# Building the node table in two halves: one-hot storage, the three-way split of x moved to other engines, two table stores, and first edge loads hoisted

A Trainium2 kernel in raw Bass, reviewed for correctness before it was run.

## The reference

~~~python
import numpy as np
import jax
import jax.numpy as jnp
def _softmax(x, axis=-1):
    return jax.nn.softmax(x, axis=axis)
def _gelu(x):
    return jax.nn.gelu(x, approximate=True)
def _silu(x):
    return jax.nn.silu(x)
def _sigmoid(x):
    return jax.nn.sigmoid(x)
def _layernorm(x, axis=-1, eps=1e-05):
    m = jnp.mean(x, axis=axis, keepdims=True)
    v = jnp.var(x, axis=axis, keepdims=True)
    return (x - m) / jnp.sqrt(v + eps)
def _scatter_add(tgt, idx, src, axis=0):
    return tgt.at[idx].add(src)
def _segment_sum(src, seg, n):
    return jax.ops.segment_sum(src, seg, n)
kernel_name = 'mk_gnn_resnorm_d1_gnn_r8_c46abb'
def setup_inputs(seed: int=0):
    np.random.seed(seed)
    _w = jnp.asarray
    def _rec_inputs():
        import jax
        import jax.numpy as jnp
        _gk = jax.random.key(seed)
        x = -0.0007083 + 1.001 * jax.random.normal(jax.random.fold_in(_gk, 1), (6250, 48), jnp.float32)
        _s = jax.random.randint(jax.random.fold_in(_gk, 2), (100000,), 0, 6250, jnp.int32)
        _d = jax.random.randint(jax.random.fold_in(_gk, 3), (100000,), 0, 6250, jnp.int32)
        _loop = jnp.arange(6250, dtype=jnp.int32)
        src = jnp.concatenate([_s, _d, _loop])
        dst = jnp.concatenate([_d, _s, _loop])
        _o = jnp.argsort(dst, stable=True)
        src = src[_o]
        dst = dst[_o]
        edge_attr_40 = jax.random.uniform(jax.random.fold_in(_gk, 12), (206250, 40), jnp.float32, 0.0, 1)
        edge_weight = jax.random.uniform(jax.random.fold_in(_gk, 14), (206250,), jnp.float32, 0.0, 6.99999)
        node_type_119 = jax.random.randint(jax.random.fold_in(_gk, 15), (6250,), 0, 119, jnp.int32)
        node_vec = jax.random.uniform(jax.random.fold_in(_gk, 16), (6250,), jnp.float32, 0.0, 1.49999)
        return (x, src, dst, edge_attr_40, edge_weight, node_type_119, node_vec)
    x, src, dst, edge_attr_40, edge_weight, node_type_119, node_vec = _rec_inputs()
    def _L0_gnn_setup():
        import jax, jax.numpy as jnp
        import numpy as np
        CUTOFF = 6.0
        LN_EPS = 1e-05
        key = jax.random.key(seed)
        ks = jax.random.split(key, 16)
        N, E, H, R, NEL, G = (6250, 100000, 48, 40, 119, 32)
        inp = {'h': jax.random.normal(ks[0], (N, H), jnp.float32), 'edge_index': jax.random.randint(ks[1], (2, E), 0, N, jnp.int64), 'edge_attr': jax.random.uniform(ks[2], (E, R), jnp.float32), 'distances': jax.random.uniform(ks[3], (E,), jnp.float32) * 7.0, 'atom_z': jax.random.randint(ks[4], (N,), 0, NEL, jnp.int64), 'node_mult': jax.random.uniform(ks[5], (N,), jnp.float32) + 0.5, 'batch': jnp.zeros((N,), jnp.int64), 'W1': jax.random.normal(ks[6], (H, R), jnp.float32) / np.sqrt(R), 'b1': jax.random.normal(ks[7], (H,), jnp.float32) * 0.01, 'W2': jax.random.normal(ks[8], (H, H), jnp.float32) / np.sqrt(H), 'b2': jax.random.normal(ks[9], (H,), jnp.float32) * 0.01, 'emb': jax.random.normal(ks[10], (NEL, G), jnp.float32) * 0.01, 'adaptW': jax.random.normal(ks[11], (G, G), jnp.float32) * 0.01, 'gamma': jnp.ones((H,), jnp.float32), 'beta': jnp.zeros((H,), jnp.float32)}
        return inp
    _L0_gnn_all = _L0_gnn_setup()
    _L0_gnn_in = {k: v for k, v in _L0_gnn_all.items() if k in ('W1', 'b1', 'W2', 'b2', 'emb', 'adaptW', 'gamma', 'beta')}
    del _L0_gnn_all
    return {'x': x, 'src': src, 'dst': dst, 'edge_attr_40': edge_attr_40, 'edge_weight': edge_weight, 'node_type_119': node_type_119, 'node_vec': node_vec, 'L0_gnn_W1': _L0_gnn_in['W1'], 'L0_gnn_b1': _L0_gnn_in['b1'], 'L0_gnn_W2': _L0_gnn_in['W2'], 'L0_gnn_b2': _L0_gnn_in['b2'], 'L0_gnn_emb': _L0_gnn_in['emb'], 'L0_gnn_adaptW': _L0_gnn_in['adaptW'], 'L0_gnn_gamma': _L0_gnn_in['gamma'], 'L0_gnn_beta': _L0_gnn_in['beta']}
def reference(x, src, dst, edge_attr_40, edge_weight, node_type_119, node_vec, L0_gnn_W1, L0_gnn_b1, L0_gnn_W2, L0_gnn_b2, L0_gnn_emb, L0_gnn_adaptW, L0_gnn_gamma, L0_gnn_beta):
    import jax
    import jax.numpy as jnp
    def _L0_gnn_ref(h, edge_index, edge_attr, distances, atom_z, node_mult, batch, W1, b1, W2, b2, emb, adaptW, gamma, beta):
        import jax, jax.numpy as jnp
        import numpy as np
        CUTOFF = 6.0
        LN_EPS = 1e-05
        src, dst = (edge_index[0], edge_index[1])
        N = h.shape[0]
        gate = jax.nn.silu(edge_attr @ W1.T + b1) @ W2.T + b2
        ei = emb[atom_z[src]]
        ej = emb[atom_z[dst]]
        adapt_logit = jnp.sum(ei * (ej @ adaptW.T), axis=-1, keepdims=True)
        gate = gate + adapt_logit
        cw = jnp.where(distances < CUTOFF, 0.5 * (jnp.cos(jnp.pi * distances / CUTOFF) + 1.0), 0.0)
        mj = node_mult[dst]
        msg = gate * h[dst] * (cw * mj)[:, None]
        agg = jax.ops.segment_sum(msg, src, num_segments=N)
        tot = jax.ops.segment_sum(mj, src, num_segments=N)
        agg = agg / jnp.clip(tot, 1e-08, None)[:, None]
        x = h + agg
        mu = jnp.mean(x, axis=-1, keepdims=True)
        var = jnp.mean(jnp.square(x - mu), axis=-1, keepdims=True)
        return (x - mu) / jnp.sqrt(var + LN_EPS) * gamma + beta
    edge_index = jnp.stack([src, dst])
    batch0 = jnp.zeros((6250,), jnp.int32)
    x = _layernorm(x + _L0_gnn_ref(x, edge_index, edge_attr_40, edge_weight, node_type_119, node_vec, batch0, L0_gnn_W1, L0_gnn_b1, L0_gnn_W2, L0_gnn_b2, L0_gnn_emb, L0_gnn_adaptW, L0_gnn_gamma, L0_gnn_beta), axis=-1)
    return x
_drawn_inputs = setup_inputs
def setup_inputs(seed=0):
    import zlib
    import numpy as np
    out = dict(_drawn_inputs(seed))
    spreads = {'L0_gnn_gamma': (1.0, 0.2), 'L0_gnn_beta': (0.0, 0.1)}
    factors = {'edge_attr_40': 5.814,
     'edge_weight': 4.808,
     'node_vec': 6.237,
     'L0_gnn_W1': 3.434,
     'L0_gnn_b1': 64.0,
     'L0_gnn_W2': 3.268,
     'L0_gnn_b2': 200.0,
     'L0_gnn_emb': 64.0,
     'L0_gnn_adaptW': 64.0}
    for name, (base, spread) in spreads.items():
        noise = np.random.default_rng([zlib.crc32(name.encode()), seed]).standard_normal(out[name].shape)
        drawn = base * np.exp(spread * noise) if base else spread * noise
        out[name] = jnp.asarray(drawn.astype(out[name].dtype))
    for name, factor in factors.items():
        out[name] = (out[name] * factor).astype(out[name].dtype)
    return out
~~~

## The kernel before

This version passed the check below.

Parts that the change does not touch are left out, as marked.

~~~python
import math
from contextlib import ExitStack
import concourse.bass as bass
from concourse import mybir
N, H, R, NEL, GE = 6250, 48, 40, 119, 32
E = 206250
P = 128
NB = -(-N // P)
T = 8
G = -(-E // (P * T))
EP = G * P * T
C = G * T
TBL = H + 1 + NEL
MW = H + 1
PW = 3 * MW
REC = (PW + 1) // 2 + 1
NA, NBL = 7, 8
J = 16
ZB = 7
K3 = 8
CH = EP // (P * K3)
CSHIFT = (P * K3).bit_length() - 1
IB = 4
IP = -(-(CH + NB) // IB)
GB, GP = 2, G // 2
ZSHIFT, ZBIAS = 18, 64
ITEMS = IB * IP
S3 = 6
CUTOFF = 6.0
EPS = 1e-5
def build(nc, x, src, src_rows, dst_rows, weight, ea, z_nodes, z_row, mult_nodes,
          w1t, b1, w2t, b2, embt, adaptwt, gamma, beta, table, node_rows, sorted_rec, out):
    f32, bf16 = mybir.dt.float32, mybir.dt.bfloat16
    i32, u32 = mybir.dt.int32, mybir.dt.uint32
    ALU, ACT, AX = mybir.AluOpType, mybir.ActivationFunctionType, mybir.AxisListType
    ctx = ExitStack()
    with ctx:
        def sb(name, shape, dt):
            return ctx.enter_context(nc.sbuf_tensor(name, shape, dt))
        def sem(name):
            return ctx.enter_context(nc.semaphore(name))
        bank4 = ctx.enter_context(nc.psum_tensor("banks0_3", [P, 4 * 512], f32))
        bank = [bank4[:, 512 * i:512 * (i + 1)] for i in range(4)] +\
            [ctx.enter_context(nc.psum_tensor(f"bank{i}", [P, 512], f32)) for i in range(4, 8)]
# ... lines 45 to 47 left out
        dist = sb("dist", [P, C], f32)
        rows_b = sb("rows_b", [GP, GB, 2, P * T], bf16)
        own_row = sb("own_row", [GP, P * T], f32)
        cutw = sb("cutw", [P, C], f32)
        big1 = sb("big1", [P, NB * 3 * TBL // 2], f32)
        big2 = sb("big2", [P, 6464], f32)
        tb = big1[:, :].bitcast(bf16).rearrange("p (b k c) -> p b k c", k=3, c=TBL)
        iota_f = sb("iota_f", [P, P], f32)
# ... lines 56 to 107 left out
        dst_t = [sb(f"dst_t{u}", [P, T], u32) for u in range(2)]
        rec_t = [sb(f"rec_t{u}", [P, T, REC], f32) for u in range(2)]
        pos_t = [sb(f"pos_t{u}", [P, T], u32) for u in range(2)]
        eat_s = sb("eat_s", [2 * R, 512], f32)
# ... lines 112 to 118 left out
        adapt = sb("adapt", [P, T], f32)
        junk = big2[:, 0:T * NEL].rearrange("p (t c) -> p t c", c=NEL)
        wm = sb("wm", [P, T], f32)
        gate_s = sb("gate_s", [P, T, H], f32)
        wh_s = sb("wh_s", [P, T, H], f32)
        msg_s = sb("msg_s", [P, T, MW], f32)
        msg_r = sb("msg_r", [P, T, MW], f32)
        rec3 = [sb(f"rec3_{u}", [P, K3, REC], f32) for u in range(S3)]
        rel3 = [sb(f"rel3_{u}", [P, K3], f32) for u in range(2)]
        oh3_all = sb("oh3_all", [P, 2 * K3 * P], f32)
        oh3 = [oh3_all[:, u * K3 * P:(u + 1) * K3 * P].bitcast(bf16)[:, 0:K3 * P]
               .rearrange("p (t c) -> p t c", c=P) for u in range(2)]
        loc_g = oh3_all[0:GP, 0:GB * P * T].rearrange("p (b e) -> p b e", b=GB)
        part3 = [sb(f"part3_{u}", [P, PW], f32) for u in range(2)]
        gam = sb("gam", [P, H], f32)
        bet = sb("bet", [P, H], f32)
        stat = [sb(f"stat{i}", [P, NB], f32) for i in range(2)]
        oh_a = big1[:, 0:C * NA // 2].bitcast(bf16).rearrange("p (g a j) -> p g a j", a=NA, j=J)
        oh_b = big2[:, 0:C * NBL // 2].bitcast(bf16).rearrange("p (b c) -> p b c", b=NBL)
        dig_a, dig_b = (cutw[:, o:o + C // 2].bitcast(bf16) for o in (0, C // 2))
        work = sb("work", [P, NB * P], f32)
        zrow_i = work[0:NEL, :].bitcast(i32)
        WW, WO = T * 3 * TBL // 2, T * P // 2
        win_t = [work[:, u * WW:(u + 1) * WW].bitcast(bf16).rearrange("p (t c) -> p t c", t=T) for u in range(2)]
        oht = [work[:, 2 * WW + 2 * u * WO:2 * WW + 2 * (u + 1) * WO].bitcast(bf16)
               .rearrange("p (k e) -> p k e", k=2) for u in range(2)]
        dst_g, src_g = (big1[0:GP, 8192 + o:8192 + o + GB * P * T].bitcast(i32)
                        .rearrange("p (b e) -> p b e", b=GB) for o in (0, GB * P * T))
        row_t = [a[:, 0:P * T].bitcast(bf16) for a in (src_i, dist)]
        zoh = sb("zoh", [NEL, ZB * P], bf16)
        xm = big2[:, 0:NB * MW].rearrange("p (b c) -> p b c", c=MW)
        xm_r = big2[:, 2560:2560 + NB * MW].rearrange("p (b c) -> p b c", c=MW)
        SW = (NB + 1) * PW
        sums = big1[:, 0:SW].rearrange("p (b k c) -> p b k c", k=3, c=MW)
        xn = big1[:, SW:SW + NB * H].rearrange("p (b c) -> p b c", c=H)
        y1 = big1[:, SW + NB * H:SW + 2 * NB * H].rearrange("p (b c) -> p b c", c=H)
        rec_b = [a[:, :, :].bitcast(bf16)[:, :, 0:PW].rearrange("p t (k c) -> p t k c", k=3) for a in rec_t]
        y2 = big2[:, 0:NB * H].rearrange("p (b c) -> p b c", c=H)
        sq = big2[:, 2560:2560 + NB * H].rearrange("p (b c) -> p b c", c=H)
        names = """src_in dist_in consts_in z_in zrow_in x_in dstg_in srcg_in table_out row_table_out rows_b_ready
            pool_turn pool_step consts_ready dve_step hist_in hist_ready digits_ready base_psum base_read
            pt_psum pt_ready at_psum at_ready at3_ready zoh_ready rows_psum rows_ready xm_ready split_step split_ready
            zb_ready dist_clip cos_ready cut_half cutw_ready hilo_ready low_ready low_psum windows_ready
            hi_ready oht_ready place_psum place_picked place_f_ready place_i_ready pos_ready
            z_ready zs_ready base_moved eat_psum eat_ready
            hid_psum hid_ready gate_psum gate_ready win_psum win_read adapt_ready wm_ready wh_ready
            msg_ready part0_ready left_ready part1_ready rec_ready side_ready items_diag item_psum items_ready
            rel_ready oh3_ready part_psum part_ready part_added sums_zero xn_in gb_in
# ... lines 167 to 173 left out
        rec_out = [sem(f"rec_out{u}") for u in range(2)]
        rec3_in = [sem(f"rec3_in{u}") for u in range(S3)]
        block = ctx.enter_context(nc.Block())
        def over_last(ap, n):
# ... lines 178 to 180 left out
        win_bank = bank4[:, :].rearrange("p (k c) -> p k c", k=T // 2)[:, :, 0:2 * TBL]\
            .rearrange("p k (t c) -> p k t c", t=2)
        mlp_bank, gate_psum, place_psum = bank[4], bank[5], bank[7]
        gate_bank = gate_psum[:, 0:T * H].rearrange("p (t c) -> p t c", c=H)
        place_bank = place_psum[:, 0:T * NB].rearrange("p (t c) -> p t c", c=NB)
        count_bank = place_psum[:, T * NB:(T + 1) * NB]
        HALF = G // 2
        @block.sync
        def _(sp):
            sp.dma_start(src_i[:, :], src).then_inc(s["src_in"], 16)
            sp.dma_start(dst_g, dst_rows.rearrange("(g b p) t -> g b (p t)", b=GB, p=P).bitcast(i32))\
                .then_inc(s["dstg_in"], 16)
            sp.dma_start(src_g, src_rows.rearrange("(g b p) t -> g b (p t)", b=GB, p=P))\
                .then_inc(s["srcg_in"], 16)
            sp.dma_start(z_i[:, :], z_nodes).then_inc(s["z_in"], 16)
            sp.dma_start(mult_s[:, :], mult_nodes).then_inc(s["z_in"], 16)
            sp.dma_start(dist[:, :], weight).then_inc(s["dist_in"], 16)
            sp.dma_start(zrow_i, z_row.partition_broadcast(NEL)).then_inc(s["zrow_in"], 16)
            sp.wait_ge(s["hist_ready"], 1)
            sp.dma_start(xm[:, :, 0:H], x.rearrange("(b p) c -> p b c", p=P)).then_inc(s["x_in"], 16)
            sp.wait_ge(s["rows_b_ready"], GB)
            sp.dma_start(node_rows.rearrange("(g b) e -> g (b e)", b=GB),
                         rows_b[:, :, :, :].rearrange("g b k e -> g (b k e)")).then_inc(s["row_table_out"], 16)
            sp.wait_ge(s["rows_ready"], NB)
            sp.wait_ge(s["split_ready"], 1)
            sp.dma_start(table.rearrange("(b p) c -> p b c", p=P),
                         tb.rearrange("p b k c -> p b (k c)")).then_inc(s["table_out"], 16)
            sp.wait_ge(s["table_out"], 16)
            sp.wait_ge(s["row_table_out"], 16)
            sp.wait_ge(s["cutw_ready"], 1)
            def group(i, u, first, low):
                g = 2 * i + u
                if not first:
                    sp.wait_ge(s["eat_psum"], g - 1)
                sp.dma_start(ea_t[u][:, :], ea[bass.ds(g * P, P), :]).then_inc(ea_in[u], 16)
                if not first:
                    sp.wait_ge(s["oht_ready"], g - 1)
                sp.dma_start(row_t[u], node_rows[bass.ds(g, 1), :].rearrange("a e -> (a e)")
                             .partition_broadcast(P)).then_inc(row_in[u], 16)
                if low is not None:
                    if not first:
                        sp.wait_ge(s["win_psum"], g - 1)
                    sp.dma_start(win_t[u][:, 0, :], table[bass.ds(low, P), :]).then_inc(win_in[u], 16)
                else:
                    if not first:
                        sp.wait_ge(rows_in[u], P * i)
                    sp.dma_start(dst_t[u][:, :], dst_rows[bass.ds(g * P, P), :]).then_inc(idx_in[u], 16)
            def lows(i):
                return [sp.value_load(low_i[0:1, bass.ds(i + u * GP, 1)], min_val=0, max_val=(NB - 1) * P)
                        for u in range(2)]
            sp.wait_ge(s["windows_ready"], 2)
            fast = sp.value_load(windowed[0:1, 0:1], min_val=0, max_val=1)
            with sp.If(fast > 0):
                for u, low in enumerate(lows(0)):
                    group(0, u, True, low)
                with sp.Fori(1, HALF) as i:
                    for u, low in enumerate(lows(i)):
                        group(i, u, False, low)
            with sp.Else():
                for u in range(2):
                    group(0, u, True, None)
                with sp.Fori(1, HALF) as i:
                    for u in range(2):
                        group(i, u, False, None)
            sp.wait_ge(s["table_out"], 16)
            sp.dma_start(xn, x.rearrange("(b p) c -> p b c", p=P)).then_inc(s["xn_in"], 16)
            sp.wait_ge(s["items_ready"], 1)
            for u in range(2):
                sp.wait_ge(rec_out[u], 16 * T * HALF)
            def chunks(i):
                return [sp.value_load(item_chk[0:1, bass.ds(S3 * i + u, 1)], min_val=0, max_val=CH - 1)
                        for u in range(S3)]
            def chunk(i, u, first, c):
                j = S3 * i + u
                if not first:
                    sp.wait_ge(s["part_psum"], j - S3 + 1)
                sp.dma_start(rec3[u][:, :, :],
                             sorted_rec[bass.ds(c * (P * K3), P * K3), :]
                             .rearrange("(p t) c -> p t c", t=K3)).then_inc(rec3_in[u], 16)
            for u, c in enumerate(chunks(0)):
                chunk(0, u, True, c)
            with sp.Fori(1, ITEMS // S3) as i:
                for u, c in enumerate(chunks(i)):
                    chunk(i, u, False, c)
            sp.wait_ge(s["y_ready"], 1)
# ... lines 266 to 271 left out
        def _(pool):
# ... lines 273 to 280 left out
            iota(iota_b[:, :], [[1, P]], 0)
            iota(iota_p[:, :], [[0, 1]], 1)
            iota(row_i[:, :], [[0, 1]], 1)
            iota(under_f[:, :, :], [[-1, NBL], [1, NB + 1]], 0)
# ... lines 285 to 296 left out
                link(pool.affine_select(out=m[:, :], in_=m[:, :], compare_op=ALU.not_equal, fill=1.0,
                                        base=0, pattern=[[-1, P]], channel_multiplier=1))
            link(pool.affine_select(out=before_b[:, :], in_=before_b[:, :], compare_op=ALU.is_gt, fill=0.0,
                                    base=0, pattern=[[1, P]], channel_multiplier=-1))
            pool.memset(w1bd[:, :], 0.0).then_inc(s["consts_ready"], 1)
            pool.memset(w2bd[:, :], 0.0).then_inc(s["consts_ready"], 1)
            pool.wait_ge(s["x_in"], 16)
            pool.wait_ge(s["z_in"], 32)
            pool.wait_ge(s["digits_ready"], 1)
            pool.wait_ge(s["rows_b_ready"], GB)
            part = [tb[:, :, k, 0:MW] for k in range(3)]
            link(pool.tensor_copy(xm[:, :, H], mult_s[:, :]))
            link(pool.tensor_copy(part[0], xm))
            link(pool.tensor_tensor(xm_r, xm, part[0], ALU.subtract))
            link(pool.tensor_copy(part[1], xm_r))
            link(pool.tensor_tensor(xm_r, xm_r, part[1], ALU.subtract))
            pool.tensor_copy(part[2], xm_r).then_inc(s["split_ready"], 1)
            def gather(i, u):
                pool.wait_ge(idx_in[u], 16 * i + 16)
                pool.sem_inc(s["pool_turn"], 1)
                for t in range(T):
                    pool.indirect_dma_start(win_t[u][:, t, :], None, table,
                                            bass.IndirectOffsetOnAxis(ap=dst_t[u][:, t:t + 1], axis=0))\
                        .then_inc(rows_in[u], 16)
            def scatter(i, u):
# ... lines 322 to 324 left out
                pool.wait_ge(s["pos_ready"], g + 1)
                pool.sem_inc(s["pool_turn"], 1)
                for t in range(T):
                    pool.indirect_dma_start(sorted_rec, bass.IndirectOffsetOnAxis(ap=pos_t[u][:, t:t + 1], axis=0),
                                            rec_t[u][:, t, :], None).then_inc(rec_out[u], 16)
            pool.wait_ge(s["windows_ready"], 2)
            pool.wait_ge(s["table_out"], 16)
            fast = pool.value_load(windowed[0:1, 0:1], min_val=0, max_val=1)
            with pool.If(fast > 0):
                with pool.Fori(0, HALF) as i:
                    scatter(i, 0)
                    scatter(i, 1)
            with pool.Else():
                gather(0, 0)
                gather(0, 1)
                with pool.Fori(0, HALF - 1) as i:
                    scatter(i, 0)
                    gather(i + 1, 0)
# ... lines 343 to 349 left out
            def buckets(i):
                return [pool.value_load(item_bkt[0:1, bass.ds(S3 * i + u, 1)], min_val=0, max_val=NB)
                        for u in range(S3)]
            def add_item(i, u, first, b):
                j = S3 * i + u
                pool.wait_ge(s["part_ready"], j + 1)
                if not first or u:
                    pool.wait_ge(s["part_added"], j)
                pool.sem_inc(s["pool_turn"], 1)
                dest = big1[:, bass.ds(b * PW, PW)]
                pool.tensor_tensor(dest, dest, part3[u % 2][:, :], ALU.add).then_inc(s["part_added"], 1)
            for u, b in enumerate(buckets(0)):
                add_item(0, u, True, b)
            with pool.Fori(1, ITEMS // S3) as i:
                for u, b in enumerate(buckets(i)):
                    add_item(i, u, False, b)
        @block.scalar
        def _(act):
# ... lines 368 to 376 left out
            act.dma_start(bet[:, :], beta.partition_broadcast(P)).then_inc(s["gb_in"], 16)
            act.wait_ge(s["pt_psum"], 1)
            act.activation(pt_s[:, :], bank[1][0:GE, 0:NEL], ACT.Copy).then_inc(s["pt_ready"], 1)
            act.wait_ge(s["at_psum"], 1)
            act.activation(at_s[:, :], bank[1][0:NEL, 128:128 + NEL], ACT.Copy).then_inc(s["at_ready"], 1)
            act.wait_ge(s["dist_clip"], 1)
            act.activation(cutw[:, :], cutw[:, :], ACT.Sin, bias=half_pi[:, :],
                           scale=-math.pi / CUTOFF).then_inc(s["cos_ready"], 1)
            act.wait_ge(s["digits_ready"], 1)
            act.wait_ge(s["rows_b_ready"], GB)
            with act.Fori(0, NB // ZB) as i:
                for k in range(ZB):
                    act.wait_ge(s["rows_psum"], ZB * i + k + 1)
                    act.activation(tb[:, bass.ds(i * ZB + k, 1), :, MW:TBL].rearrange("p b k c -> p (b k) c"),
                                   bank[1 + k][:, 0:3 * NEL].rearrange("p (k c) -> p k c", k=3),
                                   ACT.Copy).then_inc(s["rows_ready"], 1)
            def group(i, u, first):
                g = 2 * i + u
                prev = not first or u > 0
                act.wait_ge(s["eat_psum"], g + 1)
                if prev:
                    act.wait_ge(s["hid_psum"], g)
                act.activation(eat_s[:, :], mlp_bank[0:2 * R, :], ACT.Copy).then_inc(s["eat_ready"], 1)
                act.wait_ge(s["hid_psum"], g + 1)
                if prev:
                    act.wait_ge(s["gate_psum"], g)
                act.activation(hid_s[0:2 * H, :], mlp_bank[0:2 * H, :], ACT.Silu,
                               bias=b1c[:, :]).then_inc(s["hid_ready"], 1)
            def parts(i, u, first):
                g = 2 * i + u
                if not first:
                    act.wait_ge(rec_out[u], P * i)
                act.activation(rec_t[u][:, :, REC - 1], src_f[:, bass.ds(g * T, T)], ACT.Copy)\
                    .then_inc(s["side_ready"], 1)
                act.wait_ge(s["msg_ready"], g + 1)
                act.activation(rec_b[u][:, :, 0, :], msg_s[:, :, :], ACT.Copy).then_inc(s["part0_ready"], 1)
                act.wait_ge(s["left_ready"], g + 1)
                act.activation(rec_b[u][:, :, 1, :], msg_r[:, :, :], ACT.Copy).then_inc(s["part1_ready"], 1)
            act.wait_ge(s["hilo_ready"], 1)
            group(0, 0, True)
            group(0, 1, True)
            parts(0, 0, True)
            group(1, 0, False)
            parts(0, 1, True)
            group(1, 1, False)
            parts(1, 0, False)
            with act.Fori(2, HALF) as i:
                group(i, 0, False)
                parts(i - 1, 1, False)
                group(i, 1, False)
                parts(i, 0, False)
            parts(HALF - 1, 1, False)
            def item(i, u, first):
                j = 2 * i + u
                act.wait_ge(s["part_psum"], j + 1)
                if not first:
                    act.wait_ge(s["part_added"], j - 1)
                act.activation(part3[u][:, :], bank[u][:, 0:PW], ACT.Copy).then_inc(s["part_ready"], 1)
            item(0, 0, True)
            item(0, 1, True)
# ... lines 437 to 443 left out
        def _(dve):
# ... lines 445 to 455 left out
            for a in range(NA):
                nc.vector.tensor_scalar(oh_a[:, :, a, :], dig_a.rearrange("p (g j) -> p g j", j=J), float(a), None,
                                        ALU.is_equal)\
                    .then_inc(s["hist_in"], 1)
            for b in range(NBL):
                nc.vector.tensor_scalar(oh_b[:, b, :], dig_b, float(b), None, ALU.is_equal)\
                    .then_inc(s["hist_in"], 1)
            dve.wait_ge(s["hist_in"], NA + NBL)
# ... lines 464 to 472 left out
            link(nc.vector.tensor_scalar(under_f[:, :, :], under_f[:, :, :], row_af[:, 0:1], None, ALU.is_gt))
            link(nc.vector.tensor_scalar(same_j[:, :], iota_f[:, 0:J], row_af[:, 1:2], None, ALU.is_equal))
            dve.wait_ge(s["dstg_in"], 16)
            link(nc.vector.tensor_reduce(low_g[:, :], dst_g, AX.X, ALU.min))
            link(nc.vector.tensor_reduce(high_g[:, :], dst_g, AX.X, ALU.max))
            link(nc.vector.tensor_scalar(low_g[:, :], low_g[:, :], float((NB - 1) * P), None, ALU.min))
            link(nc.vector.tensor_tensor(high_g[:, :], high_g[:, :], low_g[:, :], ALU.subtract))
            link(nc.vector.tensor_scalar(fits[:, :], high_g[:, :], float(P), None, ALU.is_lt))
            nc.vector.tensor_tensor(low_dg[:, :, :], over_last(low_g[:, :], GP), over_mid(ident_f[0:GP, 0:GP], GB),
                                    ALU.mult).then_inc(s["low_ready"], 1)
            dve.wait_ge(s["hist_ready"], 1)
            link(nc.vector.tensor_tensor(diag[:, :, :],
                                         bank[0][0:NA * J, 0:J * NBL].rearrange("p (b j) -> p b j", b=NBL),
                                         over_mid(same_j[0:NA * J, :], NBL), ALU.mult))
            nc.vector.reduce_sum(digits[:, :], diag[:, :, :], axis=AX.X).then_inc(s["digits_ready"], 1)
            dve.wait_ge(s["base_psum"], 1)
            nc.vector.tensor_copy(base[:, :], bank[0][:, 256:256 + NB + 1]).then_inc(s["base_read"], 1)
            dve.wait_ge(s["base_read"], 1)
            link(nc.vector.tensor_copy(base_i[:, :], base[:, :]))
            dve.wait_ge(s["low_psum"], 1)
            link(nc.vector.reduce_sum(fit_all[:, 0:1], bank[0][:, 0:GB], axis=AX.X))
            link(nc.vector.tensor_scalar(fit_all[:, 1:2], fit_all[:, 0:1], G - 0.5, None, ALU.is_gt))
            nc.vector.tensor_copy(low_i[:, :], bank[0][0:1, 64:64 + G]).then_inc(s["windows_ready"], 1)
            nc.vector.tensor_copy(windowed[:, :], fit_all[0:1, 1:2]).then_inc(s["windows_ready"], 1)
            dve.wait_ge(s["srcg_in"], 16)
            link(nc.vector.tensor_scalar(src_g, src_g, P - 1, None, ALU.bitwise_and))
            link(nc.vector.tensor_copy(rows_b[:, :, 0, :], src_g))
            for b in range(GB):
                link(nc.vector.scalar_tensor_tensor(loc_g[:, b, :], dst_g[:, b, :], low_g[:, b:b + 1],
                                                    own_row[:, :], ALU.subtract, ALU.subtract))
                nc.vector.scalar_tensor_tensor(rows_b[:, b, 1, :], loc_g[:, b, :], fit_all[0:GP, 1:2],
                                               own_row[:, :], ALU.mult, ALU.add).then_inc(s["rows_b_ready"], 1)
            dve.wait_ge(s["at_ready"], 1)
            link(nc.vector.tensor_copy(at3[:, 0, :], at_s[:, :]))
            link(nc.vector.tensor_tensor(at_r[:, :], at_s[:, :], at3[:, 0, :], ALU.subtract))
            link(nc.vector.tensor_copy(at3[:, 1, :], at_r[:, :]))
            link(nc.vector.tensor_tensor(at_r[:, :], at_r[:, :], at3[:, 1, :], ALU.subtract))
            nc.vector.tensor_copy(at3[:, 2, :], at_r[:, :]).then_inc(s["at3_ready"], 1)
            dve.wait_ge(s["zrow_in"], 16)
            dve.wait_ge(s["z_in"], 32)
            nc.vector.tensor_scalar(z_b[:, :], z_i[:, :], float(-ZBIAS), float(1 << ZSHIFT), ALU.add, ALU.mult)\
                .then_inc(s["zb_ready"], 1)
            def types(i, first):
                if not first:
                    dve.wait_ge(s["rows_psum"], ZB * i)
                nc.vector.tensor_scalar(zoh[:, :], zrow_i[:, bass.ds(i * (ZB * P), ZB * P)], iota_p[0:NEL, :],
                                        None, ALU.is_equal).then_inc(s["zoh_ready"], 1)
            types(0, True)
            with dve.Fori(1, NB // ZB) as i:
                types(i, False)
            dve.wait_ge(s["cos_ready"], 1)
            link(nc.vector.tensor_scalar(cutw[:, :], cutw[:, :], 1.0, 0.5, ALU.add, ALU.mult))
            nc.vector.scalar_tensor_tensor(cutw[:, :], dist[:, :], CUTOFF, cutw[:, :],
                                           ALU.is_lt, ALU.mult).then_inc(s["cutw_ready"], 1)
            link(nc.vector.tensor_scalar(tmp_i[:, :], base_i[:, 0:NB], CSHIFT, None, ALU.arith_shift_right))
            link(nc.vector.tensor_scalar(first_c[:, :], tmp_i[:, :], float(CH - 1), None, ALU.min))
# ... lines 529 to 532 left out
            link(nc.vector.tensor_tensor(last_c[:, :], tmp_f[:, :], first_c[:, :], ALU.max))
            link(nc.vector.tensor_tensor(last_c[:, :], last_c[:, :], first_c[:, :], ALU.subtract))
            link(nc.vector.tensor_scalar(last_c[:, :], last_c[:, :], 1.0, None, ALU.add))
            link(nc.vector.tensor_tensor_scan(ends[:, :], ones_f[:, 0:NB], last_c[:, :], 0.0, ALU.mult, ALU.add))
            link(nc.vector.tensor_tensor(tmp_f[:, :], last_c[:, :], ends[:, :], ALU.subtract))
            link(nc.vector.tensor_tensor(first_c[:, :], first_c[:, :], tmp_f[:, :], ALU.add))
            link(nc.vector.memset(shift[:, :], 0.0))
            link(nc.vector.tensor_tensor(shift[:, 0:NB - 1], first_c[:, 1:NB], first_c[:, 0:NB - 1], ALU.subtract))
            link(nc.vector.tensor_tensor(past[:, :, :], over_mid(ends[:, :], IB), over_last(item_no[:, :], NB),
                                         ALU.is_le))
# ... lines 543 to 550 left out
            dve.wait_ge(s["item_psum"], 2)
            link(nc.vector.tensor_scalar(item_low[:, :], bank[6][:, 0:ITEMS], float(P), None, ALU.mult))
            nc.vector.tensor_copy(item_bkt[:, :], bank[6][0:1, 0:ITEMS]).then_inc(s["items_ready"], 1)
            nc.vector.tensor_copy(item_chk[:, :], bank[7][0:1, 0:ITEMS]).then_inc(s["items_ready"], 1)
            dve.wait_ge(s["cutw_ready"], 1)
            def one_hots(g, i, u, again):
                if again:
                    dve.wait_ge(s["place_psum"], g - 1)
                nc.vector.tensor_tensor(oh_hi[u][:, :, :], over_last(hi_i[:, bass.ds(g * T, T)], NB),
                                        over_mid(iota_f[:, 0:NB], T), ALU.is_equal).then_inc(s["hi_ready"], 1)
                dve.wait_ge(row_in[u], 16 * i + 16)
                if again:
                    dve.wait_ge(s["win_psum"], g - 1)
                nc.vector.tensor_scalar(oht[u].rearrange("p k e -> p (k e)"), row_t[u], iota_p[:, :], None,
                                        ALU.is_equal).then_inc(s["oht_ready"], 1)
            def places(g, u):
                dve.wait_ge(s["hi_ready"], g + 1)
# ... lines 568 to 593 left out
            def message(g, i, u):
                dve.wait_ge(s["win_psum"], g + 1)
                dve.wait_ge(s["zs_ready"], g + 1)
                for t in range(T):
                    nc.vector.scalar_tensor_tensor(junk[:, t, :], iota_f[:, 0:NEL], zs[:, t:t + 1],
                                                   win_bank[:, t // 2, t % 2, MW:TBL], ALU.is_equal, ALU.mult,
                                                   accum_out=adapt[:, t:t + 1]).then_inc(s["adapt_ready"], 1)
                nc.vector.tensor_copy(two(msg_s[:, :, H:MW]), win_bank[:, :, :, H:MW]).then_inc(s["wm_ready"], 1)
                dve.wait_ge(s["wm_ready"], 2 * g + 1)
                nc.vector.tensor_tensor(wm[:, :], msg_s[:, :, H], cutw[:, bass.ds(g * T, T)], ALU.mult)\
# ... lines 604 to 648 left out
            last_part(G - 1, 1)
            def item(i, u, first):
                j = S3 * i + u
                v = u % 2
# ... lines 653 to 655 left out
                nc.vector.tensor_scalar(rel3[v][:, :], rec3[u][:, :, REC - 1], item_low[:, bass.ds(j, 1)], None,
                                        ALU.subtract).then_inc(s["rel_ready"], 1)
                dve.wait_ge(s["rel_ready"], j + 1)
                nc.vector.tensor_tensor(oh3[v][:, :, :], over_mid(iota_f[:, :], K3), over_last(rel3[v][:, :], P),
                                        ALU.is_equal).then_inc(s["oh3_ready"], 1)
            for u in range(S3):
                item(0, u, True)
# ... lines 663 to 691 left out
            nc.vector.tensor_tensor(y2, y1, over_last(stat[0][:, :], H), ALU.mult).then_inc(s["y_ready"], 1)
        @block.tensor
        def _(pe):
            pe.wait_ge(s["consts_in"], 16 * 10)
            nc.tensor.matmul(bank[1][0:GE, 0:NEL], adwt_s[:, :], embt_s[:, :], start=True, stop=True)\
                .then_inc(s["pt_psum"], 1)
            pe.wait_ge(s["pt_ready"], 1)
            nc.tensor.matmul(bank[1][0:NEL, 128:128 + NEL], pt_s[:, :], embt_s[:, :], start=True, stop=True)\
                .then_inc(s["at_psum"], 1)
            pe.wait_ge(s["hist_in"], NA + NBL)
            hist = bank[0][0:NA * J, 0:J * NBL]
            def count(c, start, stop):
                return nc.tensor.matmul(hist, oh_a[:, c].rearrange("p a j -> p (a j)"), oh_b[:, :, c * J:(c + 1) * J],
                                        start=start, stop=stop)
            for c in range(C // J):
                last = count(c, c == 0, c == C // J - 1)
            last.then_inc(s["hist_ready"], 1)
            pe.wait_ge(s["digits_ready"], 1)
            for b in range(NBL):
                last = nc.tensor.matmul(bank[0][:, 256:256 + NB + 1],
                                        digits[:, b:b + 1].to_broadcast([NA * J, P]), under_f[0:NA * J, b, :],
                                        start=b == 0, stop=b == NBL - 1)
            last.then_inc(s["base_psum"], 1)
            pe.wait_ge(s["low_ready"], 1)
            pe.wait_ge(s["base_read"], 1)
            nc.tensor.matmul(bank[0][:, 0:GB], ones_f[0:GP, :], fits[:, :], start=True, stop=True)
            nc.tensor.matmul(bank[0][:, 64:64 + G], ones_f[0:GP, :], low_dg[:, :, :], start=True, stop=True)\
                .then_inc(s["low_psum"], 1)
            pe.wait_ge(s["at3_ready"], 1)
            def types(i, first):
                pe.wait_ge(s["zoh_ready"], i + 1)
                for k in range(ZB):
                    if not first:
                        pe.wait_ge(s["rows_ready"], ZB * i + k - ZB + 1)
                    nc.tensor.matmul(bank[1 + k][:, 0:3 * NEL], zoh[:, k * P:(k + 1) * P],
                                     at3[:, :, :].rearrange("z k c -> z (k c)"), start=True, stop=True)\
                        .then_inc(s["rows_psum"], 1)
            types(0, True)
            with pe.Fori(1, NB // ZB) as i:
                types(i, False)
            pe.wait_ge(s["rows_ready"], NB)
            for w in range(2):
                pe.wait_ge(s["items_diag"], w + 1)
                nc.tensor.matmul(bank[6 + w][:, 0:ITEMS], ones_f[0:IP, :],
                                 item_dg[:, w].rearrange("p b c -> p (b c)"), start=True, stop=True)\
                    .then_inc(s["item_psum"], 1)
            pe.wait_ge(s["items_ready"], 2)
            pe.wait_ge(s["windows_ready"], 2)
            pe.wait_ge(s["zb_ready"], 1)
            def group(i, u, first, windowed):
                g = 2 * i + u
                prev = not first or u > 0
                pe.wait_ge(ea_in[u], 16 * i + 16)
                if prev:
                    pe.wait_ge(s["hid_ready"], g)
                for k in range(T // 2):
                    last = nc.tensor.transpose(mlp_bank[0:2 * R, k * P:(k + 1) * P],
                                               ea_t[u][:, 2 * R * k:2 * R * (k + 1)], ident_f[:, :])
                last.then_inc(s["eat_psum"], 1)
                pe.wait_ge(s["hi_ready"], g + 1)
                if prev:
                    pe.wait_ge(s["base_moved"], g)
                nc.tensor.matmul(place_bank, ident_f[:, :], over_mid(base[:, 0:NB], T), start=True, stop=False,
                                 skip_group_check=True)
                nc.tensor.matmul(place_bank, before_b[:, :], oh_hi[u][:, :, :], start=False, stop=False,
                                 skip_group_check=True)
                for t in range(T - 1):
# ... lines 759 to 800 left out
            with pe.Else():
                groups(False)
            def item(i, u, first):
                j = S3 * i + u
                v = u % 2
# ... lines 806 to 818 left out
def kernel(x, src, dst, edge_attr_40, edge_weight, node_type_119, node_vec, L0_gnn_W1, L0_gnn_b1,
# ... lines 820 to 851 left out
    for name, a in arrays.items():
# ... lines 853 to 856 left out
        args.append(nc.dram_tensor(name, a.shape, dt, kind="ExternalInput").ap())
    args.append(nc.dram_tensor("node_table", (NB * P, 3 * TBL), mybir.dt.bfloat16, kind="Internal").ap())
    args.append(nc.dram_tensor("node_rows", (G, 2 * P * T), mybir.dt.bfloat16, kind="Internal").ap())
    args.append(nc.dram_tensor("sorted_rec", (EP, REC), mybir.dt.float32, kind="Internal").ap())
    args.append(nc.dram_tensor("out", (N, H), mybir.dt.float32, kind="ExternalOutput").ap())
# ... lines 862 to 864 left out
~~~

## The change

The change shortens the path to the first edge group. The bf16 three-way split of `x` and `node_mult` leaves Pool: ScalarE writes the parts and VectorE subtracts them in place. All 49 node-type one-hot blocks get their own space in `big2`, so VectorE no longer waits for TensorE between rounds. The table is stored as blocks 0–27 and then 28–48, each store issued once its half is complete, and the first attribute and row loads go out before the table has landed. `xm` moves into the still idle `rec3` storage so that `x` can be loaded at once.

~~~diff
--- before.py
+++ after.py
@@ -16,8 +16,9 @@
 REC = (PW + 1) // 2 + 1
 NA, NBL = 7, 8
 J = 16
 ZB = 7
+ZL = 4
 K3 = 8
 CH = EP // (P * K3)
 CSHIFT = (P * K3).bit_length() - 1
 IB = 4
@@ -122,9 +123,11 @@
         gate_s = sb("gate_s", [P, T, H], f32)
         wh_s = sb("wh_s", [P, T, H], f32)
         msg_s = sb("msg_s", [P, T, MW], f32)
         msg_r = sb("msg_r", [P, T, MW], f32)
-        rec3 = [sb(f"rec3_{u}", [P, K3, REC], f32) for u in range(S3)]
+        rec3_all = sb("rec3_all", [P, S3 * K3 * REC], f32)
+        rec3 = [rec3_all[:, u * K3 * REC:(u + 1) * K3 * REC].rearrange("p (t c) -> p t c", c=REC)
+                for u in range(S3)]
         rel3 = [sb(f"rel3_{u}", [P, K3], f32) for u in range(2)]
         oh3_all = sb("oh3_all", [P, 2 * K3 * P], f32)
         oh3 = [oh3_all[:, u * K3 * P:(u + 1) * K3 * P].bitcast(bf16)[:, 0:K3 * P]
                .rearrange("p (t c) -> p t c", c=P) for u in range(2)]
@@ -144,11 +147,10 @@
                .rearrange("p (k e) -> p k e", k=2) for u in range(2)]
         dst_g, src_g = (big1[0:GP, 8192 + o:8192 + o + GB * P * T].bitcast(i32)
                         .rearrange("p (b e) -> p b e", b=GB) for o in (0, GB * P * T))
         row_t = [a[:, 0:P * T].bitcast(bf16) for a in (src_i, dist)]
-        zoh = sb("zoh", [NEL, ZB * P], bf16)
-        xm = big2[:, 0:NB * MW].rearrange("p (b c) -> p b c", c=MW)
-        xm_r = big2[:, 2560:2560 + NB * MW].rearrange("p (b c) -> p b c", c=MW)
+        zoh = big2[0:NEL, 0:NB * P // 2].bitcast(bf16)
+        xm = rec3_all[:, 0:NB * MW].rearrange("p (b c) -> p b c", c=MW)
         SW = (NB + 1) * PW
         sums = big1[:, 0:SW].rearrange("p (b k c) -> p b k c", k=3, c=MW)
         xn = big1[:, SW:SW + NB * H].rearrange("p (b c) -> p b c", c=H)
         y1 = big1[:, SW + NB * H:SW + 2 * NB * H].rearrange("p (b c) -> p b c", c=H)
@@ -156,9 +158,9 @@
         y2 = big2[:, 0:NB * H].rearrange("p (b c) -> p b c", c=H)
         sq = big2[:, 2560:2560 + NB * H].rearrange("p (b c) -> p b c", c=H)
         names = """src_in dist_in consts_in z_in zrow_in x_in dstg_in srcg_in table_out row_table_out rows_b_ready
             pool_turn pool_step consts_ready dve_step hist_in hist_ready digits_ready base_psum base_read
-            pt_psum pt_ready at_psum at_ready at3_ready zoh_ready rows_psum rows_ready xm_ready split_step split_ready
+            pt_psum pt_ready at_psum at_ready at3_ready zoh_ready rows_psum rows_ready xm_ready split_ready left_x_ready
             zb_ready dist_clip cos_ready cut_half cutw_ready hilo_ready low_ready low_psum windows_ready
             hi_ready oht_ready place_psum place_picked place_f_ready place_i_ready pos_ready
             z_ready zs_ready base_moved eat_psum eat_ready
             hid_psum hid_ready gate_psum gate_ready win_psum win_read adapt_ready wm_ready wh_ready
@@ -184,8 +186,9 @@
         gate_bank = gate_psum[:, 0:T * H].rearrange("p (t c) -> p t c", c=H)
         place_bank = place_psum[:, 0:T * NB].rearrange("p (t c) -> p t c", c=NB)
         count_bank = place_psum[:, T * NB:(T + 1) * NB]
         HALF = G // 2
+        HALVES = ((0, ZL * ZB), (ZL * ZB, NB))
         @block.sync
         def _(sp):
             sp.dma_start(src_i[:, :], src).then_inc(s["src_in"], 16)
             sp.dma_start(dst_g, dst_rows.rearrange("(g b p) t -> g b (p t)", b=GB, p=P).bitcast(i32))\
@@ -195,29 +198,30 @@
             sp.dma_start(z_i[:, :], z_nodes).then_inc(s["z_in"], 16)
             sp.dma_start(mult_s[:, :], mult_nodes).then_inc(s["z_in"], 16)
             sp.dma_start(dist[:, :], weight).then_inc(s["dist_in"], 16)
             sp.dma_start(zrow_i, z_row.partition_broadcast(NEL)).then_inc(s["zrow_in"], 16)
-            sp.wait_ge(s["hist_ready"], 1)
             sp.dma_start(xm[:, :, 0:H], x.rearrange("(b p) c -> p b c", p=P)).then_inc(s["x_in"], 16)
             sp.wait_ge(s["rows_b_ready"], GB)
             sp.dma_start(node_rows.rearrange("(g b) e -> g (b e)", b=GB),
                          rows_b[:, :, :, :].rearrange("g b k e -> g (b k e)")).then_inc(s["row_table_out"], 16)
-            sp.wait_ge(s["rows_ready"], NB)
-            sp.wait_ge(s["split_ready"], 1)
-            sp.dma_start(table.rearrange("(b p) c -> p b c", p=P),
-                         tb.rearrange("p b k c -> p b (k c)")).then_inc(s["table_out"], 16)
-            sp.wait_ge(s["table_out"], 16)
+            for h, (b0, b1_) in enumerate(HALVES):
+                sp.wait_ge(s["rows_ready"], b1_)
+                sp.wait_ge(s["split_ready"], 3 * h + 3)
+                sp.dma_start(table[b0 * P:b1_ * P, :].rearrange("(b p) c -> p b c", p=P),
+                             tb[:, b0:b1_].rearrange("p b k c -> p b (k c)")).then_inc(s["table_out"], 16)
             sp.wait_ge(s["row_table_out"], 16)
             sp.wait_ge(s["cutw_ready"], 1)
-            def group(i, u, first, low):
+            def attributes(i, u, first):
                 g = 2 * i + u
                 if not first:
                     sp.wait_ge(s["eat_psum"], g - 1)
                 sp.dma_start(ea_t[u][:, :], ea[bass.ds(g * P, P), :]).then_inc(ea_in[u], 16)
                 if not first:
                     sp.wait_ge(s["oht_ready"], g - 1)
                 sp.dma_start(row_t[u], node_rows[bass.ds(g, 1), :].rearrange("a e -> (a e)")
                              .partition_broadcast(P)).then_inc(row_in[u], 16)
+            def window(i, u, first, low):
+                g = 2 * i + u
                 if low is not None:
                     if not first:
                         sp.wait_ge(s["win_psum"], g - 1)
                     sp.dma_start(win_t[u][:, 0, :], table[bass.ds(low, P), :]).then_inc(win_in[u], 16)
@@ -229,21 +233,25 @@
                 return [sp.value_load(low_i[0:1, bass.ds(i + u * GP, 1)], min_val=0, max_val=(NB - 1) * P)
                         for u in range(2)]
             sp.wait_ge(s["windows_ready"], 2)
             fast = sp.value_load(windowed[0:1, 0:1], min_val=0, max_val=1)
+            for u in range(2):
+                attributes(0, u, True)
+            sp.wait_ge(s["table_out"], 32)
             with sp.If(fast > 0):
                 for u, low in enumerate(lows(0)):
-                    group(0, u, True, low)
+                    window(0, u, True, low)
                 with sp.Fori(1, HALF) as i:
                     for u, low in enumerate(lows(i)):
-                        group(i, u, False, low)
+                        attributes(i, u, False)
+                        window(i, u, False, low)
             with sp.Else():
                 for u in range(2):
-                    group(0, u, True, None)
+                    window(0, u, True, None)
                 with sp.Fori(1, HALF) as i:
                     for u in range(2):
-                        group(i, u, False, None)
-            sp.wait_ge(s["table_out"], 16)
+                        attributes(i, u, False)
+                        window(i, u, False, None)
             sp.dma_start(xn, x.rearrange("(b p) c -> p b c", p=P)).then_inc(s["xn_in"], 16)
             sp.wait_ge(s["items_ready"], 1)
             for u in range(2):
                 sp.wait_ge(rec_out[u], 16 * T * HALF)
@@ -299,19 +307,8 @@
             link(pool.affine_select(out=before_b[:, :], in_=before_b[:, :], compare_op=ALU.is_gt, fill=0.0,
                                     base=0, pattern=[[1, P]], channel_multiplier=-1))
             pool.memset(w1bd[:, :], 0.0).then_inc(s["consts_ready"], 1)
             pool.memset(w2bd[:, :], 0.0).then_inc(s["consts_ready"], 1)
-            pool.wait_ge(s["x_in"], 16)
-            pool.wait_ge(s["z_in"], 32)
-            pool.wait_ge(s["digits_ready"], 1)
-            pool.wait_ge(s["rows_b_ready"], GB)
-            part = [tb[:, :, k, 0:MW] for k in range(3)]
-            link(pool.tensor_copy(xm[:, :, H], mult_s[:, :]))
-            link(pool.tensor_copy(part[0], xm))
-            link(pool.tensor_tensor(xm_r, xm, part[0], ALU.subtract))
-            link(pool.tensor_copy(part[1], xm_r))
-            link(pool.tensor_tensor(xm_r, xm_r, part[1], ALU.subtract))
-            pool.tensor_copy(part[2], xm_r).then_inc(s["split_ready"], 1)
             def gather(i, u):
                 pool.wait_ge(idx_in[u], 16 * i + 16)
                 pool.sem_inc(s["pool_turn"], 1)
                 for t in range(T):
@@ -327,9 +324,9 @@
                 for t in range(T):
                     pool.indirect_dma_start(sorted_rec, bass.IndirectOffsetOnAxis(ap=pos_t[u][:, t:t + 1], axis=0),
                                             rec_t[u][:, t, :], None).then_inc(rec_out[u], 16)
             pool.wait_ge(s["windows_ready"], 2)
-            pool.wait_ge(s["table_out"], 16)
+            pool.wait_ge(s["table_out"], 32)
             fast = pool.value_load(windowed[0:1, 0:1], min_val=0, max_val=1)
             with pool.If(fast > 0):
                 with pool.Fori(0, HALF) as i:
                     scatter(i, 0)
@@ -381,16 +378,27 @@
             act.activation(at_s[:, :], bank[1][0:NEL, 128:128 + NEL], ACT.Copy).then_inc(s["at_ready"], 1)
             act.wait_ge(s["dist_clip"], 1)
             act.activation(cutw[:, :], cutw[:, :], ACT.Sin, bias=half_pi[:, :],
                            scale=-math.pi / CUTOFF).then_inc(s["cos_ready"], 1)
-            act.wait_ge(s["digits_ready"], 1)
-            act.wait_ge(s["rows_b_ready"], GB)
-            with act.Fori(0, NB // ZB) as i:
+            def adapt_rows(i):
                 for k in range(ZB):
                     act.wait_ge(s["rows_psum"], ZB * i + k + 1)
                     act.activation(tb[:, bass.ds(i * ZB + k, 1), :, MW:TBL].rearrange("p b k c -> p (b k) c"),
                                    bank[1 + k][:, 0:3 * NEL].rearrange("p (k c) -> p k c", k=3),
                                    ACT.Copy).then_inc(s["rows_ready"], 1)
+            def split(h, k):
+                act.wait_ge(s["left_x_ready"], 2 * h + k + 1)
+                b0, b1_ = HALVES[h]
+                act.activation(tb[:, b0:b1_, k, 0:MW], xm[:, b0:b1_, :], ACT.Copy).then_inc(s["split_ready"], 1)
+            act.wait_ge(s["digits_ready"], 1)
+            for k in range(3):
+                split(0, k)
+                adapt_rows(k)
+            adapt_rows(3)
+            act.wait_ge(s["rows_b_ready"], GB)
+            for k in range(3):
+                split(1, k)
+                adapt_rows(ZL + k)
             def group(i, u, first):
                 g = 2 * i + u
                 prev = not first or u > 0
                 act.wait_ge(s["eat_psum"], g + 1)
@@ -479,48 +487,60 @@
             link(nc.vector.tensor_tensor(high_g[:, :], high_g[:, :], low_g[:, :], ALU.subtract))
             link(nc.vector.tensor_scalar(fits[:, :], high_g[:, :], float(P), None, ALU.is_lt))
             nc.vector.tensor_tensor(low_dg[:, :, :], over_last(low_g[:, :], GP), over_mid(ident_f[0:GP, 0:GP], GB),
                                     ALU.mult).then_inc(s["low_ready"], 1)
+            dve.wait_ge(s["at_ready"], 1)
+            link(nc.vector.tensor_copy(at3[:, 0, :], at_s[:, :]))
+            link(nc.vector.tensor_tensor(at_r[:, :], at_s[:, :], at3[:, 0, :], ALU.subtract))
+            link(nc.vector.tensor_copy(at3[:, 1, :], at_r[:, :]))
+            link(nc.vector.tensor_tensor(at_r[:, :], at_r[:, :], at3[:, 1, :], ALU.subtract))
+            nc.vector.tensor_copy(at3[:, 2, :], at_r[:, :]).then_inc(s["at3_ready"], 1)
             dve.wait_ge(s["hist_ready"], 1)
             link(nc.vector.tensor_tensor(diag[:, :, :],
                                          bank[0][0:NA * J, 0:J * NBL].rearrange("p (b j) -> p b j", b=NBL),
                                          over_mid(same_j[0:NA * J, :], NBL), ALU.mult))
             nc.vector.reduce_sum(digits[:, :], diag[:, :, :], axis=AX.X).then_inc(s["digits_ready"], 1)
+            def types(i):
+                nc.vector.tensor_scalar(zoh[:, i * ZB * P:(i + 1) * ZB * P], zrow_i[:, i * ZB * P:(i + 1) * ZB * P],
+                                        iota_p[0:NEL, :], None, ALU.is_equal).then_inc(s["zoh_ready"], 1)
+            def left_x(h, k):
+                dve.wait_ge(s["split_ready"], 3 * h + k + 1)
+                b0, b1_ = HALVES[h]
+                nc.vector.tensor_tensor(xm[:, b0:b1_, :], xm[:, b0:b1_, :], tb[:, b0:b1_, k, 0:MW], ALU.subtract)\
+                    .then_inc(s["left_x_ready"], 1)
+            dve.wait_ge(s["zrow_in"], 16)
+            dve.wait_ge(s["z_in"], 32)
+            dve.wait_ge(s["x_in"], 16)
+            nc.vector.tensor_copy(xm[:, :, H], mult_s[:, :]).then_inc(s["left_x_ready"], 1)
+            types(0)
+            types(1)
             dve.wait_ge(s["base_psum"], 1)
             nc.vector.tensor_copy(base[:, :], bank[0][:, 256:256 + NB + 1]).then_inc(s["base_read"], 1)
+            left_x(0, 0)
+            types(2)
             dve.wait_ge(s["base_read"], 1)
             link(nc.vector.tensor_copy(base_i[:, :], base[:, :]))
             dve.wait_ge(s["low_psum"], 1)
             link(nc.vector.reduce_sum(fit_all[:, 0:1], bank[0][:, 0:GB], axis=AX.X))
             link(nc.vector.tensor_scalar(fit_all[:, 1:2], fit_all[:, 0:1], G - 0.5, None, ALU.is_gt))
             nc.vector.tensor_copy(low_i[:, :], bank[0][0:1, 64:64 + G]).then_inc(s["windows_ready"], 1)
             nc.vector.tensor_copy(windowed[:, :], fit_all[0:1, 1:2]).then_inc(s["windows_ready"], 1)
+            left_x(0, 1)
+            types(3)
             dve.wait_ge(s["srcg_in"], 16)
             link(nc.vector.tensor_scalar(src_g, src_g, P - 1, None, ALU.bitwise_and))
             link(nc.vector.tensor_copy(rows_b[:, :, 0, :], src_g))
             for b in range(GB):
                 link(nc.vector.scalar_tensor_tensor(loc_g[:, b, :], dst_g[:, b, :], low_g[:, b:b + 1],
                                                     own_row[:, :], ALU.subtract, ALU.subtract))
                 nc.vector.scalar_tensor_tensor(rows_b[:, b, 1, :], loc_g[:, b, :], fit_all[0:GP, 1:2],
                                                own_row[:, :], ALU.mult, ALU.add).then_inc(s["rows_b_ready"], 1)
-            dve.wait_ge(s["at_ready"], 1)
-            link(nc.vector.tensor_copy(at3[:, 0, :], at_s[:, :]))
-            link(nc.vector.tensor_tensor(at_r[:, :], at_s[:, :], at3[:, 0, :], ALU.subtract))
-            link(nc.vector.tensor_copy(at3[:, 1, :], at_r[:, :]))
-            link(nc.vector.tensor_tensor(at_r[:, :], at_r[:, :], at3[:, 1, :], ALU.subtract))
-            nc.vector.tensor_copy(at3[:, 2, :], at_r[:, :]).then_inc(s["at3_ready"], 1)
-            dve.wait_ge(s["zrow_in"], 16)
-            dve.wait_ge(s["z_in"], 32)
+            for i in range(ZL, NB // ZB):
+                types(i)
             nc.vector.tensor_scalar(z_b[:, :], z_i[:, :], float(-ZBIAS), float(1 << ZSHIFT), ALU.add, ALU.mult)\
                 .then_inc(s["zb_ready"], 1)
-            def types(i, first):
-                if not first:
-                    dve.wait_ge(s["rows_psum"], ZB * i)
-                nc.vector.tensor_scalar(zoh[:, :], zrow_i[:, bass.ds(i * (ZB * P), ZB * P)], iota_p[0:NEL, :],
-                                        None, ALU.is_equal).then_inc(s["zoh_ready"], 1)
-            types(0, True)
-            with dve.Fori(1, NB // ZB) as i:
-                types(i, False)
+            left_x(1, 0)
+            left_x(1, 1)
             dve.wait_ge(s["cos_ready"], 1)
             link(nc.vector.tensor_scalar(cutw[:, :], cutw[:, :], 1.0, 0.5, ALU.add, ALU.mult))
             nc.vector.scalar_tensor_tensor(cutw[:, :], dist[:, :], CUTOFF, cutw[:, :],
                                            ALU.is_lt, ALU.mult).then_inc(s["cutw_ready"], 1)
@@ -722,9 +742,9 @@
                 pe.wait_ge(s["zoh_ready"], i + 1)
                 for k in range(ZB):
                     if not first:
                         pe.wait_ge(s["rows_ready"], ZB * i + k - ZB + 1)
-                    nc.tensor.matmul(bank[1 + k][:, 0:3 * NEL], zoh[:, k * P:(k + 1) * P],
+                    nc.tensor.matmul(bank[1 + k][:, 0:3 * NEL], zoh[:, bass.ds(i * (ZB * P) + k * P, P)],
                                      at3[:, :, :].rearrange("z k c -> z (k c)"), start=True, stop=True)\
                         .then_inc(s["rows_psum"], 1)
             types(0, True)
             with pe.Fori(1, NB // ZB) as i:
~~~

## The check

The check is the build for the chip, then a run in the instruction-level simulator with its race detector on. The run must end, and the outputs must be finite and agree with the reference within bounds. The ways it can end:

A. it passes
B. a data race: two accesses to the same memory (SBUF, PSUM or DRAM) that nothing orders, a PSUM bank conflict among them
C. a semaphore race: a wait that different increments can meet, or an increment or clear that is not ordered with a wait and can change what the wait sees
D. deadlock or hang: instructions wait on each other for ever, whether the build finds the cycle, the simulator stops, or the run times out
E. NaN or inf turns up in an output or on the way
F. wrong values: finite, but they differ from the reference by more than the check allows
G. a read of memory that was never written or still holds another tile's data, or an access out of bounds
H. the build refuses the kernel: no space, an operand or instruction that the hardware rules do not allow, or a check of the builder such as low-precision accumulation
I. the chip stops the program with an error

## The review, before the run

**Split handshake (highest risk).**
- `left_x_ready` has five increments, all from VectorE: the `mult_s` copy, then `left_x(0,0)`, `(0,1)`, `(1,0)`, `(1,1)`.
- `split(h, k)` waits for `2 * h + k + 1`, which gives 1, 2, 3 and 3, 4, 5. At each value its half is in the right state.
- `split_ready` reaches 6, all from ScalarE. `left_x` waits for `3 * h + k + 1`: 1, 2, 4, 5.
- Each in-place subtraction follows ScalarE's read of the same half, and each split follows the subtraction. `split(0,2)` and `left_x(1,0)` touch different blocks.

**Deadlock.**
- VectorE publishes digits, the `mult_s` copy, `types(0)`, `types(1)` and `base_read` before its first wait on a split. `split(0,0)` needs only digits and the copy.
- `left_x(0,1)` needs `split(0,1)`, which sits behind `adapt_rows(0)`. That needs PE `types(0)`, hence `low_psum` (after `base_read`), `at3_ready` and `zoh_ready` 1, all published by then.
- `zoh_ready` 4 and `rows_b_ready` 2 come before ScalarE's second half can need anything later. `types(4..6)` precede `left_x(1,0)`. No cycle.
- The earlier `at_ready` wait depends on PE and ScalarE work that precedes `hist_in` and `dist_clip`. The old type loop already required `dist_clip` to come earlier.

**`big1`.**
- A table block takes 252 fp32 columns, so the first half ends at 7056. `dst_g` starts at 8192, so dropping `rows_b_ready` there is safe.
- `oh_a` (columns 0–5655) is released through `hist_ready`, then `digits_ready`.
- The second half waits `act.wait_ge(s["rows_b_ready"], GB)`.

**`big2`.**
- `zoh` takes 3136 fp32 columns, exactly 49·128 bf16. It overlays `oh_b`; VectorE passes `hist_ready` before `types(0)`.
- `junk` overlays it later, behind `win_psum`, which PE raises after all type matmuls.
- The largest PE slice ends at 6·896 + 6·128 + 128 = 6272, in bounds.

**`rec3_all`.** It has 3600 columns and `xm` needs 2401. The first `rec3` load follows SP's wait for `split_ready` 6, so the last `xm` reads and writes are over. No early user remains, so the `x` load needs no `hist_ready`.

**`work`.** `win_t` and `oht` overlay `zrow_i`. SP's `rows_ready` 49 covers every type comparison through `zoh_ready`, PE and ScalarE. Pool inherits this through `table_out`.

**Table stores.**
- They wait for `rows_ready` 28 with `split_ready` 3, then 49 with 6.
- Both stores raise `table_out`. The Trainium skill's DMA page warns that a partial count may mix two transfers in flight, but the visible waits ask for the full 32.
- SP passes 32 before any window load and before `xn` overwrites `big1`. Pool passes 32 before its gathers.

**Hoisted loads.** `attributes(0, u, True)` follows the `row_table_out` and `cutw_ready` waits, so `node_rows`, `src_i` and `dist` are free. The first `oht` writes that the old `table_out` wait held back do not touch `big1`, so dropping it here loses nothing.

**PSUM.** Type matmuls use banks 1–7. Reuse waits for `rows_ready` of the same bank, and bank 1's early read is covered by `at3_ready`. VectorE reads bank 0 meanwhile, a different bank, which the skill's PSUM page allows.

**Numerics and space.** The bf16 parts and fp32 residuals are the same arithmetic as before. ScalarE Copy into bf16 parts is already used for messages. The separate `zoh` allocation goes away, so SBUF use falls.

**Least trust.** The stationary operand `zoh[:, bass.ds(i * (ZB * P) + k * P, P)]` is the only register-addressed PE operand in view. The same form on bitcast views already works on ScalarE and VectorE. Next come unseen lines: a leftover wait for `table_out` 16, a use of the removed `split_step`, or an unseen alias of `at_r` or `at3`. Nothing visible points to one.

A 88%, B 4%, C 1%, D 2%, E 0.5%, F 1%, G 1%, H 2%, I 0.5%

Forecast: A.

## The result

The version passed the check.

## Which parts matter

Each of these was run through the same check:

- the change without its part at lines 204 to 245 (from `sp.wait_ge(s["rows_ready"], NB)`) of the kernel before: deadlocked ("DeadlockException: Deadlock detected! / simulate(): machine quiescent with 13 timeline(s) still parked — deadlock: /   core 0 I-1323: parked on SemWait { wait: SyncWait { sync_type: semaphore, id: 192, ant_name: Some("rec_out0"), wait_mode: sem_ge_imm, wait_value: Some(128), wait_reg: None }, receive_overhead_ns: 8 }")

## Why

The result is a pass. One run with a part left out bears on the table stores; the rest is read from the code.

**Table stores.** The new SP code issues one store per half, and each adds 16 to `table_out`. SP waits `sp.wait_ge(s["table_out"], 32)` before any window load. Pool waits `pool.wait_ge(s["table_out"], 32)` before its branch on `fast`, hence before any gather or scatter.

The run without the SP part kept the single store, so `table_out` could reach only 16. In code order, Pool's wait for 32 stands ahead of its first `scatter`, and Pool is the only engine seen raising `rec_out`. ScalarE's `act.wait_ge(rec_out[u], P * i)` asks for 128 at i = 1, u = 0, in `parts(1, 0, False)`. The tool named `rec_out0` with wait value 128, which fits: ScalarE waits on Pool, and Pool on a store that does not exist. Pool's own parking is inferred, since the message prints one of 13 timelines.

**Split handshake.** `left_x_ready` rises five times, only on VectorE. ScalarE waits for 1, 2, 3, then 3, 4, 5. `split_ready` rises six times, only on ScalarE. VectorE waits for 1, 2, 4, 5, and SP for 3 and 6. Each in-place subtraction therefore follows the ScalarE read of its half, and each next part follows the subtraction. The round trip also orders VectorE's write of column `H` before its own later read. Waiting for `3 * h + k` in `left_x` would let the subtraction overtake the copy (not run).

**Order on VectorE.** `left_x(0, 1)` waits for `split_ready` 2. ScalarE gives that only after `adapt_rows(0)`, which needs TensorE's first type matmuls. TensorE reaches those only past its waits for `base_read` and `at3_ready`. VectorE publishes both ahead of `left_x(0, 1)`: `base_read` a few lines before it, and `at3_ready` because the `at3` block was moved above the `hist_ready` wait. Left in its old place behind the `rows_b` work, it would close a cycle over three engines (not run).

**`big1`.** A block of the table takes 3·168/2 = 252 fp32 columns. The first 28 blocks end at 7056, below `dst_g` at 8192. The second half does overlap `dst_g` and `src_g`, and stands behind `act.wait_ge(s["rows_b_ready"], GB)`. A first half of 35 blocks would end at 8820 and write over indices still to be read, if that wait stayed where it is (not run). `oh_a` is released by `digits_ready`.

**`big2` and `rec3_all`.** `zoh` holds 49·128 bf16 in 3136 columns and lies over `oh_b`. VectorE passes `dve.wait_ge(s["hist_ready"], 1)` before `types(0)`. With `xm` in `rec3_all`, the load of `x` no longer touches `oh_b`, so SP may drop its own `hist_ready` wait. Dropping that wait with `xm` still in `big2` would have raced with the count matmuls (not run). SP passes `split_ready` 6 long before the first `rec3` load.

**Not settled.** The run left out the stores and the hoisted loads together, so it says nothing of the hoisting alone. The passing run exercises the handshake, the reordering and the overlays, but no run leaves any of them out. Left-out lines may hold further users.

## On a chip

The two stores share `table_out` while both may be in flight, and the Trainium skill's page "DMA: Bandwidth & Descriptors" says a partial count does not tell which bytes have landed; the visible waits take the full 32, so this part should hold on a chip too. No chip run and no times are shown, so whether the change is faster there rests on nothing shown.

## The review in hindsight

The review forecast A and was right. The step that decided it was counting both sides of the split handshake and then following `left_x(0,1)` back through `adapt_rows(0)`, TensorE, `base_read` and `at3_ready`: "all published by then". That closes the most dangerous cycle the new order could have made.

Its line that the visible waits ask for the full 32 is the one the run bears on, for Pool's wait: with a single store left in SP, Pool's wait for 32 can never be met, and the kernel deadlocked.

The review treated the earlier `at3` block only as a risk to be cleared. It could have added that the move is needed, since the old position puts `at3_ready` behind `left_x(0, 1)`. That is an omission, not an error. The place it trusted least, the register-addressed stationary operand, built and ran.

## What to carry to other kernels

When one transfer is split into several that raise the same semaphore, raise every wait on it to the new total together with the producer: here a producer left at 16 against a wait for 32 deadlocked the kernel. The first name in such a report may be far downstream, so trace back from the parked semaphore to whoever should have raised it. When two transfers in flight share a semaphore, wait for the full sum, because a partial count does not tell which bytes landed.
